# A change to a kernel

A Trainium2 kernel in raw Bass. Each change is traced through the code before it is run; then its result is given, and at the end why.

## The inputs

From the reference program:

~~~python
kernel_name = 'mk_seq_postln_d1_jaxref_r4_bc0ee2'
~~~

The reference program's inputs, by name, type and shape:

~~~text
L0_attn_x: float32 [4, 512, 1024]
L0_attn_w1: float32 [1024, 1024]
L0_attn_w2: float32 [1024, 1024]
L0_attn_b2: float32 [1024]
L0_attn_sparse_mask: float32 [1024, 1024]
L0_ffn_qweight: int32 [8, 1024, 32]
L0_ffn_lut4: float32 [1024, 16]
L0_ffn_lut8: float32 [1024, 256]
L0_ffn_bias: float32 [1024]
~~~

## The kernel

This version passes the check below. Parts that the changes do not touch are left out, as marked.

~~~python
import numpy as np
from contextlib import ExitStack
import concourse.bass as bass
from concourse import mybir
P = 128
EPS = 1e-5
EST_T = 64.0
LIN_SLOPE, LIN_INTER = 1.0, 0.0
PASS_SIGNALS = ("tokens_copied", "tokens_turned", "tokens_hi", "tokens_lo", "weights_turned", "weights_hi",
                "weights_lo", "half_done", "biased", "summed", "half_stats", "tile_stats", "variance", "rstd",
                "normed", "low_rows_loaded", "compared", "blended")
def pass_semaphores(new, prefix):
    sems = {name: new(f"{prefix}_{name}") for name in PASS_SIGNALS}
    sems["stored"] = [new(f"{prefix}_stored{s}") for s in range(4)]
    return sems
def post_ln_block(nc, x_rows, x_cols, w1, w2_cols, b2, mask, qbits, lut4, lut8, bias, eye, out):
    f32, f32r, bf16 = mybir.dt.float32, mybir.dt.float32r, mybir.dt.bfloat16
    i32, u32, u16 = mybir.dt.int32, mybir.dt.uint32, mybir.dt.uint16
    ALU, ACT = mybir.AluOpType, mybir.ActivationFunctionType
    TOKENS, D = x_rows.shape
    TILES = TOKENS // P
    KB = D // P
    HALF = D // 2
    WORDS = D // 32
    W16 = 2 * WORDS
    LOW_BITS, HIGH_BITS = 4, 8
    RING = 4
    WARM_UP = 12
    MASK_SLOT = KB // 2
    CHUNKS = 2 * KB
    ctx = ExitStack()
    with ctx:
        def sb(name, shape, dt):
            return ctx.enter_context(nc.sbuf_tensor(name, shape, dt))
        def sem(name):
            return ctx.enter_context(nc.semaphore(name))
        mat_hi = sb("mat_hi", [P, KB, D], f32r)
        mat_lo = sb("mat_lo", [P, KB, D], f32r)
        weights = sb("weights", [P, KB, D], f32)
        stage = sb("stage", [P, 3, D], f32)
        split_hi = sb("split_hi", [P, 2, D], f32r)
        split_lo = sb("split_lo", [P, 2, D], f32r)
        row_bc = sb("row_bc", [P, D], f32)
        decode = sb("decode", [P, 2 * D + 3 * D], u16)
        ident = sb("ident", [P, P], f32)
# ... lines 46 to 54 left out
        high_bits = sb("high_bits", [P, TILES], i32)
        flag = sb("flag", [1, 1], i32)
        with ExitStack() as early:
            w2_hi = early.enter_context(nc.sbuf_tensor("w2_hi", [P, KB, D], f32r))
            w2_lo = early.enter_context(nc.sbuf_tensor("w2_lo", [P, KB, D], f32r))
        x1 = sb("x1", [P, TILES, D], f32)
        acc = ctx.enter_context(nc.psum_tensor("acc", [P, 8, HALF], f32))
# ... lines 62 to 66 left out
        STAGE_OF = (0, 2)
# ... lines 68 to 70 left out
        any_high = gate[:, 3 * TILES + 2:3 * TILES + 3]
        one_col = gate[:, 3 * TILES + 3:3 * TILES + 4]
        inv_d, neg_inv_d, eps_col, zero_col = (gate[:, n:n + 1] for n in range(3 * TILES + 4, 3 * TILES + 8))
        norm, half_powers, high = (gate[:, n * TILES:(n + 1) * TILES] for n in range(3))
        def banks(b):
            return acc[:, b:b + 2, :].rearrange("p b n -> p (b n)")
        def permuted(row):
            return row.rearrange("p (w s) -> p s w", s=16)
        w1_loaded = [sem(f"w1_loaded{s}") for s in range(2)]
        w2_first_loaded = [sem(f"w2_first_loaded{t}") for t in range(2)]
        w2_loaded = [sem(f"w2_loaded{s}") for s in range(2)]
        mask_loaded = [sem(f"mask_loaded{s}") for s in range(4)]
        lut_loaded, eye_loaded, q_loaded = sem("lut_loaded"), sem("eye_loaded"), sem("q_loaded")
        b2_loaded, bias_loaded = sem("b2_loaded"), sem("bias_loaded")
# ... lines 85 to 101 left out
        DECODE_COUNT = 12
        DECODED_ALL = DECODE_COUNT * KB
        STEPS = 8
        EARLY = {1: 1, 2: 1, 3: 1, 4: 2, 5: 1, 6: 2, 7: 1, 10: 2, 11: 2, 12: 2, 13: 2, 14: 2, 15: 1}
        EARLY_ALL = sum(EARLY.values())
        WEIGHT_BANKS = (6, 0, 4, 6, 0, 4, 6, 4)
        LATE_TILES = TILES - 2
        def steps_by(j):
            return EARLY_ALL + -(-(STEPS * KB - EARLY_ALL) * min(j + 1, LATE_TILES) // LATE_TILES)
        def blocks_started(first, end):
            return [n // STEPS for n in range(first, end) if n % STEPS == 0]
        HIGH_STEPS = 2 + 2 * HIGH_BITS + 2 * 2 ** HIGH_BITS
        def chunk_done(eng, c):
            r, d = divmod(c, KB)
            if d < KB - 1:
                eng.wait_ge(chunk_used, (KB - 1) * r + d + 1)
            else:
                eng.wait_ge(mix_bank_done, 8 * (r + 1))
        block = ctx.enter_context(nc.Block())
        @block.sync
        def _(sp):
            def load_x_cols(j):
                sp.dma_start(stage[:, 0, :], x_cols[j]).then_inc(x_cols_loaded, 16)
            def load_mask(g):
                if g >= 4:
                    sp.wait_ge(mix_lo_made, g - 3)
                sp.dma_start(weights[:, MASK_SLOT + g % 4, :],
                             mask[g * P:(g + 1) * P, :]).then_inc(mask_loaded[g % 4], 16)
            for c in range(CHUNKS):
# ... lines 131 to 135 left out
                if c == 0:
                    for t in range(2):
                        half = slice(t * HALF, (t + 1) * HALF)
                        sp.dma_start(stage[:, 0, half], w2_cols[0:P, half]).then_inc(w2_first_loaded[t], 16)
                elif c < KB:
                    if c >= 2:
# ... lines 142 to 148 left out
                if c == 11:
                    sp.wait_ge(w2_lo_made, KB + 1)
                    load_x_cols(0)
                    sp.dma_start(stage[:, 2, :], x_rows[0:P, :]).then_inc(x_rows_loaded, 16)
                if c in (12, 13, 14, 15):
                    load_mask(c - 8)
# ... lines 155 to 161 left out
            with sp.Fori(0, TILES // RING) as g:
                for s in range(RING):
                    for t in range(2):
                        j, half = RING * g + s, slice(t * HALF, (t + 1) * HALF)
                        sp.wait_ge(low["normed"], 2 * j + t + 1)
                        sp.dma_start(out[bass.ds(j * P, P), half], weights[:, s, half]).then_inc(low["stored"][s], 16)
            sp.wait_ge(flag_made, 1)
            wanted = nc.sync.value_load(flag[0:1, 0:1], min_val=0, max_val=1)
            for s in range(RING):
                sp.wait_ge(low["stored"][s], 32 * (TILES // RING))
            with nc.sync.If(wanted > 0):
                for b in range(KB):
                    sp.dma_start(stage[:, 2, 0:HIGH_BITS * WORDS].bitcast(i32),
                                 qbits[bass.ds(b * P, P), :, :].rearrange("p n w -> p (n w)")).then_inc(
                                     high_bits_loaded, 16)
                    sp.dma_start(stage[:, 2, 256:512], lut8[bass.ds(b * P, P), :]).then_inc(high_bits_loaded, 16)
                    sp.wait_ge(high_step, HIGH_STEPS * (b + 1))
                for g in range(TILES // RING):
                    for s in range(RING):
                        j = RING * g + s
                        sp.dma_start(stage[:, 2, :], out[bass.ds(j * P, P), :]).then_inc(hi8["low_rows_loaded"], 16)
                        sp.wait_ge(hi8["blended"], j + 1)
                        sp.dma_start(out[bass.ds(j * P, P), :], stage[:, 2, :]).then_inc(hi8["stored"][s], 32)
                        sp.wait_ge(hi8["stored"][s], 32 * g + 32)
        @block.tensor
        def _(pe):
            pe.wait_ge(warm_made, 1)
            for _ in range(WARM_UP):
                nc.tensor.matmul(acc[:, 7, :], junk[:, 0:P], junk[:, 0:HALF], start=True, stop=True)
            def mix_chunk(r, d):
                pe.wait_ge(w1_lo_made, KB * r + d + 1)
                s, start, stop = d % 2, d == 0, d == KB - 1
                for t in range(2):
                    pe.wait_ge(w2_lo_made, d + 2 if d else t + 1)
                    cols = slice(t * HALF, (t + 1) * HALF)
                    for sb_ in range(4):
# ... lines 198 to 200 left out
                        if start:
                            pe.wait_ge(banks_free, 8 * r + 4 * t + sb_ + 1)
                        nc.tensor.matmul(bank, hi, w2_hi[:, d, cols], start=start, stop=False)
                        nc.tensor.matmul(bank, hi, w2_lo[:, d, cols], start=False, stop=False)
                        last = nc.tensor.matmul(bank, lo, w2_hi[:, d, cols], start=False, stop=stop)
                        if stop:
                            last.then_inc(mix_bank_done, 1)
                if not stop:
                    last.then_inc(chunk_used, 1)
            with pe.Fori(0, 2) as r:
                for d in range(KB):
                    mix_chunk(r, d)
            def product_block(b, s, k):
                hi, lo = split_hi[:, s, k * P:(k + 1) * P], split_lo[:, s, k * P:(k + 1) * P]
                for stat, mov, start, stop in ((hi, mat_hi, k == 0, False), (hi, mat_lo, False, False),
                                               (lo, mat_hi, False, k == KB - 1)):
                    for t in range(2):
                        last = nc.tensor.matmul(acc[:, b + t, :], stat, mov[:, k, t * HALF:(t + 1) * HALF],
                                                start=start, stop=stop)
                return last
            def mix_tile(j, p):
                pe.wait_ge(x_lo_made, j + 1)
                for k in range(KB):
                    pe.wait_ge(mix_lo_made, k + 1)
                    last = product_block(2 * p, p, k)
                last.then_inc(mixed, 1)
            pe.wait_ge(banks_free, 20)
            mix_tile(0, 0)
            mix_tile(1, 1)
            with pe.Fori(1, TILES // 2 - 1) as i:
                for p in range(2):
                    pe.wait_ge(mix_biased, 2 * i + p - 1)
                    mix_tile(2 * i + p, p)
            pe.wait_ge(mix_biased, TILES - 3)
            mix_tile(TILES - 2, 0)
            pe.wait_ge(eye_loaded, 16)
            def linear(sems, is_high):
                def turn(source, b, cols):
                    for n, c in enumerate(cols):
                        last = nc.tensor.transpose(acc[:, b + n // 4, (n % 4) * P:(n % 4 + 1) * P],
                                                   source(c), ident[:, :])
                    return last
                def turn_tokens(j, p, b):
                    pe.wait_ge(sems["tokens_copied"], j + 1)
                    turn(lambda k: stage[:, p, k * P:(k + 1) * P], b, range(KB)).then_inc(sems["tokens_turned"], 1)
                def turn_weights(k):
                    if k == 1 and not is_high:
                        pe.wait_ge(mix_biased, TILES - 1)
                    elif k == 2:
                        pe.wait_ge(sems["tokens_lo"], 1)
                    elif k >= 3:
                        pe.wait_ge(sems["weights_lo"], 1 + max(n for n in range(k) if WEIGHT_BANKS[n] == WEIGHT_BANKS[k]))
                    turn(lambda ob: weights[:, ob, k * P:(k + 1) * P], WEIGHT_BANKS[k],
                         range(KB)).then_inc(sems["weights_turned"], 1)
                def linear_tile(j, p):
                    pe.wait_ge(sems["tokens_lo"], j + 1)
                    for t in range(2):
                        cols = slice(t * HALF, (t + 1) * HALF)
                        for k in range(KB):
                            hi, lo = split_hi[:, p, k * P:(k + 1) * P], split_lo[:, p, k * P:(k + 1) * P]
                            nc.tensor.matmul(acc[:, 2 * p + t, :], hi, mat_hi[:, k, cols], start=k == 0, stop=False)
                            nc.tensor.matmul(acc[:, 2 * p + t, :], hi, mat_lo[:, k, cols], start=False, stop=False)
                            last = nc.tensor.matmul(acc[:, 2 * p + t, :], lo, mat_hi[:, k, cols], start=False,
                                                    stop=k == KB - 1)
                        last.then_inc(sems["half_done"], 1)
                turn_tokens(0, 0, 4)
                pe.wait_ge(*((high_step, HIGH_STEPS * KB) if is_high else (decoded, DECODED_ALL)))
                turn_weights(0)
                if not is_high:
                    pe.wait_ge(x_lo_made, TILES)
                    pe.wait_ge(mix_biased, TILES - 2)
                for k in range(KB):
                    if not is_high:
                        product_block(2, 1, k).then_inc(mix_block_used, 1)
                    if k + 1 < KB:
                        turn_weights(k + 1)
                pe.wait_ge(sems["weights_lo"], 1 + max(n for n in range(KB) if WEIGHT_BANKS[n] == 0))
                for k in range(KB):
                    pe.wait_ge(sems["weights_lo"], k + 1)
                    if k == KB - 2:
                        turn_tokens(1, 1, 6)
                    last = product_block(0, 0, k)
                last.then_inc(sems["half_done"], 2)
                turn_tokens(2, 0, 4)
                if not is_high:
                    pe.wait_ge(mix_biased, TILES)
                linear_tile(1, 1)
                turn_tokens(3, 1, 6)
                with pe.Fori(1, TILES // 2 - 1) as i:
                    for p in range(2):
                        pe.wait_ge(sems["summed"], 4 * i + 2 * p - 2)
                        linear_tile(2 * i + p, p)
                        turn_tokens(2 * i + p + 2, p, 4 + 2 * p)
                pe.wait_ge(sems["summed"], 2 * TILES - 6)
                linear_tile(TILES - 2, 0)
                if not is_high:
                    pe.wait_ge(any_made, 1)
                    nc.tensor.matmul(acc[0:1, 4, 0:1], any_high, one_col, start=True,
                                     stop=True).then_inc(flag_counted, 1)
                pe.wait_ge(sems["summed"], 2 * TILES - 4)
                linear_tile(TILES - 1, 1)
            linear(low, False)
            pe.wait_ge(flag_made, 1)
            wanted = nc.tensor.value_load(flag[0:1, 0:1], min_val=0, max_val=1)
            with nc.tensor.If(wanted > 0):
                linear(hi8, True)
        @block.scalar
        def _(act):
            act.wait_ge(consts_made, 2)
            nc.scalar.activation(stats[:, 0, 0:1], half_power, ACT.Gelu)
            def load_q(b):
                act.dma_start(q_low[:, :, :], qbits[bass.ds(b * P, P), 0:LOW_BITS, :]).then_inc(q_loaded, 16)
            def split_mix_rows(g):
                act.wait_ge(banks_free, 8 + 8 * (g // 4) + 4 + g % 4 + 1)
                nc.scalar.activation(mat_hi[:, g, :], weights[:, MASK_SLOT + g % 4, :],
                                     ACT.Copy).then_inc(mix_hi_made, 1)
            for c in range(CHUNKS):
                s, d = c % 2, c % KB
                act.wait_ge(w1_loaded[s], 16 * (c // 2 + 1))
                if c >= 2:
                    chunk_done(act, c - 2)
                nc.scalar.activation(split_hi[:, s, 0:HALF], w1_stage[:, s, :], ACT.Copy).then_inc(w1_hi_made, 1)
                if c == 0:
                    for t in range(2):
                        half = slice(t * HALF, (t + 1) * HALF)
                        act.wait_ge(w2_first_loaded[t], 16)
                        nc.scalar.activation(w2_hi[:, 0, half], stage[:, 0, half], ACT.Copy).then_inc(w2_hi_made, 1)
                    load_q(0)
                    act.dma_start(ident[:, :], eye).then_inc(eye_loaded, 16)
                elif c < KB:
                    act.wait_ge(w2_loaded[s], 16 * ((d + 1) // 2))
                    nc.scalar.activation(w2_hi[:, d, :], stage[:, STAGE_OF[s], :], ACT.Copy).then_inc(w2_hi_made, 1)
                if c == KB + 1:
                    for g in range(4):
                        split_mix_rows(g)
                steps = sum(n for at, n in EARLY.items() if at < c - 2)
                for b in blocks_started(steps, steps + EARLY.get(c - 2, 0)):
                    act.wait_ge(planes_made, b + 1)
                    load_q(b + 1)
            def split_x_cols(j, p):
                act.wait_ge(x_cols_loaded, 16 * j + 16)
                nc.scalar.activation(split_hi[:, p, :], stage[:, 0, :], ACT.Copy).then_inc(x_hi_made, 1)
            for p in range(2):
                chunk_done(act, CHUNKS - 2 + p)
# ... lines 345 to 348 left out
            for b in blocks_started(steps, EARLY_ALL):
                act.wait_ge(planes_made, b + 1)
                load_q(b + 1)
            def gelu(j):
                act.wait_ge(mix_biased, j + 1)
                nc.scalar.activation(x1[:, j, :], x1[:, j, :], ACT.Gelu).then_inc(gelu_done, 1)
            def squares1(j, p, more_rows):
                col = slice(p, p + 1)
                if more_rows:
                    act.wait_ge(residual_done, j + 1)
                    act.dma_start(stage[:, 2, :], x_rows[bass.ds((j + 1) * P, P), :]).then_inc(x_rows_loaded, 16)
                act.wait_ge(mean1, j + 1)
                if j:
                    act.wait_ge(energy_ready, j)
                nc.scalar.activation(junk[:, :], x1[:, j, :], ACT.Square, bias=neg_mean[:, col],
                                     accum_out=sqsum[:, col]).then_inc(squared1, 1)
            def scale1(j, p):
                col = slice(p, p + 1)
                act.wait_ge(shift1, j + 1)
                nc.scalar.activation(x1[:, j, :], x1[:, j, :], ACT.Identity, bias=shift[:, col],
                                     scale=rstd[:, col]).then_inc(x1_ready, 1)
                act.wait_ge(x1_ready, j + 1)
                nc.scalar.activation(junk[:, :], x1[:, j, :], ACT.Square,
                                     accum_out=energy[:, bass.ds(j, 1)]).then_inc(energy_ready, 1)
            for j in range(TILES - 2):
                act.wait_ge(mixed, j + 1)
                split_x_cols(j + 2, j % 2)
                gelu(j)
                if j:
                    scale1(j - 1, (j - 1) % 2)
                squares1(j, j % 2, True)
                for b in blocks_started(steps_by(j - 1), steps_by(j)):
                    if b + 1 < KB:
                        act.wait_ge(planes_made, b + 1)
                        load_q(b + 1)
            def linear(sems, is_high):
                def split_tokens(j, p, b):
                    act.wait_ge(sems["tokens_turned"], j + 1)
                    nc.scalar.activation(split_hi[:, p, :], banks(b), ACT.Copy).then_inc(sems["tokens_hi"], 1)
                def split_weights(k):
                    act.wait_ge(sems["weights_turned"], k + 1)
                    if not is_high:
                        act.wait_ge(mix_block_used, k + 1)
                    nc.scalar.activation(mat_hi[:, k, :], banks(WEIGHT_BANKS[k]),
                                         ACT.Copy).then_inc(sems["weights_hi"], 1)
                if not is_high:
                    act.wait_ge(mixed, TILES - 1)
                split_tokens(0, 0, 4)
                if not is_high:
                    gelu(TILES - 2)
                split_weights(0)
                if not is_high:
                    scale1(TILES - 3, 1)
                split_weights(1)
                if not is_high:
                    squares1(TILES - 2, 0, True)
                split_weights(2)
                split_weights(3)
                if not is_high:
                    scale1(TILES - 2, 0)
                for k in range(4, KB):
                    split_weights(k)
                if not is_high:
                    gelu(TILES - 1)
                split_tokens(1, 1, 6)
                if not is_high:
                    squares1(TILES - 1, 1, False)
                    scale1(TILES - 1, 1)
                def tile(j, p):
                    act.wait_ge(sems["half_done"], 2 * j + 2)
                    split_tokens(j + 2, p, 4 + 2 * p)
                with act.Fori(0, TILES // 2 - 1) as i:
                    for p in range(2):
                        tile(2 * i + p, p)
            linear(low, False)
            act.wait_ge(flag_made, 1)
            wanted = nc.scalar.value_load(flag[0:1, 0:1], min_val=0, max_val=1)
            with nc.scalar.If(wanted > 0):
                linear(hi8, True)
        @block.vector
        def _(dve):
            def make_planes(b, base):
                dve.wait_ge(q_loaded, 16 * b + 16)
                if b:
                    dve.wait_ge(decoded, base)
                q16 = q_low[:, :, :].bitcast(u16)
                for s in range(16):
                    last = nc.vector.tensor_scalar(planes[:, :, s * W16:(s + 1) * W16], q16, 1 << s, None,
                                                   ALU.bitwise_and)
                last.then_inc(planes_made, 1)
                dve.wait_ge(planes_made, b + 1)
                nc.vector.tensor_scalar(bit0_mask, plane0, 0.0, -1.0, ALU.is_gt, ALU.mult).then_inc(decoded, 1)
            def quarter(b, count, q, dest):
                if q in (0, 2):
                    dve.wait_ge(decoded, count)
                for n, to in ((0, dest), (1, leaf)):
# ... lines 445 to 447 left out
                    last = nc.vector.tensor_scalar(to.bitcast(u32), bit0_mask.bitcast(u32),
                                                   lut_flip[:, b, leaf_no:leaf_no + 1],
                                                   lut[:, b, 2 * leaf_no:2 * leaf_no + 1].bitcast(u32),
                                                   ALU.bitwise_and, ALU.bitwise_xor)
                last.then_inc(decoded, 1)
                dve.wait_ge(decoded, count + 1)
                nc.vector.copy_predicated(dest, planes[:, 1, :], leaf).then_inc(decoded, 1)
            def merge(count, plane, dest, other):
                dve.wait_ge(decoded, count)
                nc.vector.copy_predicated(dest, planes[:, plane, :], other).then_inc(decoded, 1)
            def decode_step(n):
                b, step = divmod(n, STEPS)
                base, dest = DECODE_COUNT * b, weights[:, b, :]
                tmp, tmp2 = ((weights[:, b + 1, :], weights[:, b + 2, :]) if n < EARLY_ALL
                             else (x1[:, TILES - 2, :], x1[:, TILES - 1, :]))
                if step == 0:
                    make_planes(b, base)
                elif step == 1:
                    quarter(b, base + 1, 0, dest)
                elif step == 2:
                    quarter(b, base + 3, 1, tmp)
                elif step == 3:
                    merge(base + 5, 2, dest, tmp)
                elif step == 4:
                    quarter(b, base + 6, 2, tmp)
                elif step == 5:
                    quarter(b, base + 8, 3, tmp2)
                elif step == 6:
                    merge(base + 10, 2, tmp, tmp2)
                else:
                    merge(base + 11, 3, dest, tmp)
            def mask_mix_banks(r, t, sb_):
                dve.wait_ge(mask_loaded[sb_], 16 * (r + 1))
                dve.wait_ge(mix_bank_done, 8 * r + 4 * t + sb_ + 1)
                rows = weights[:, MASK_SLOT + sb_, t * HALF:(t + 1) * HALF]
                nc.vector.tensor_tensor(rows, acc[:, 4 * t + sb_, :], rows, ALU.mult).then_inc(banks_free, 1)
            def mix_lo(g):
                dve.wait_ge(mix_hi_made, g + 1)
                nc.vector.tensor_tensor(mat_lo[:, g, :], weights[:, MASK_SLOT + g % 4, :],
                                        mat_hi[:, g, :].bitcast(f32), ALU.subtract).then_inc(mix_lo_made, 1)
            def w2_lo_of(d, slot, cols):
                nc.vector.tensor_tensor(w2_lo[:, d, cols], stage[:, slot, cols], w2_hi[:, d, cols].bitcast(f32),
                                        ALU.subtract).then_inc(w2_lo_made, 1)
            def x_lo(j, p):
                dve.wait_ge(x_hi_made, j + 1)
                nc.vector.tensor_tensor(split_lo[:, p, :], stage[:, 0, :], split_hi[:, p, :].bitcast(f32),
                                        ALU.subtract).then_inc(x_lo_made, 1)
            step = 0
            for c in range(CHUNKS):
                s, d = c % 2, c % KB
                dve.wait_ge(w1_hi_made, c + 1)
                nc.vector.tensor_tensor(split_lo[:, s, 0:HALF], w1_stage[:, s, :],
                                        split_hi[:, s, 0:HALF].bitcast(f32), ALU.subtract).then_inc(w1_lo_made, 1)
                if c == 0:
                    for t in range(2):
# ... lines 503 to 532 left out
            def bias_mix(j, p):
                if j < TILES - 1:
                    dve.wait_ge(mixed, j + 1)
                else:
                    dve.wait_ge(mix_block_used, KB)
                dve.wait_ge(b2_loaded, 16)
                nc.vector.tensor_tensor(x1[:, j, :], banks(2 * p), row_bc[:, :], ALU.add).then_inc(mix_biased, 1)
            def residual(j, p):
                dve.wait_ge(gelu_done, j + 1)
                dve.wait_ge(x_rows_loaded, 16 * j + 16)
                nc.vector.scalar_tensor_tensor(x1[:, j, :], x1[:, j, :], 1.0, stage[:, 2, :], ALU.mult, ALU.add,
                                               accum_out=zsum[:, p:p + 1]).then_inc(residual_done, 1)
            for j in range(TILES - 2):
                bias_mix(j, j % 2)
                for n in range(steps_by(j - 1), steps_by(j)):
                    if n == steps_by(j - 1) + 1:
                        residual(j, j % 2)
                    decode_step(n)
            def linear(sems, is_high):
                def copy_tokens(j, p):
                    if not is_high:
                        dve.wait_ge(x1_ready, j + 1)
                    nc.vector.tensor_copy(stage[:, p, :].rearrange("p (s w) -> p s w", s=16),
                                          permuted(x1[:, j, :])).then_inc(sems["tokens_copied"], 1)
                def tokens_lo(j, p, b):
                    dve.wait_ge(sems["tokens_hi"], j + 1)
                    nc.vector.tensor_tensor(split_lo[:, p, :], banks(b), split_hi[:, p, :].bitcast(f32),
                                            ALU.subtract).then_inc(sems["tokens_lo"], 1)
                def weights_lo(k):
                    dve.wait_ge(sems["weights_hi"], k + 1)
                    nc.vector.tensor_tensor(mat_lo[:, k, :], banks(WEIGHT_BANKS[k]), mat_hi[:, k, :].bitcast(f32),
                                            ALU.subtract).then_inc(sems["weights_lo"], 1)
                def add_bias(j, s):
                    nc.vector.tensor_tensor(weights[:, s, :], x1[:, j, :], row_bc[:, :],
                                            ALU.add).then_inc(sems["biased"], 1)
                if not is_high:
                    dve.wait_ge(decoded, DECODED_ALL)
                    dve.wait_ge(x_lo_made, TILES)
                copy_tokens(0, 0)
                copy_tokens(1, 1)
                if not is_high:
                    bias_mix(TILES - 2, 0)
                tokens_lo(0, 0, 4)
                weights_lo(0)
                if not is_high:
                    residual(TILES - 2, 0)
                dve.wait_ge(sems["tokens_turned"], 1)
                copy_tokens(2, 0)
                for k in range(1, KB):
                    weights_lo(k)
                if not is_high:
                    bias_mix(TILES - 1, 1)
                    residual(TILES - 1, 1)
                tokens_lo(1, 1, 6)
                dve.wait_ge(sems["weights_turned"], KB)
                dve.wait_ge(bias_loaded, 16)
                if not is_high:
                    dve.wait_ge(x1_ready, 2)
                add_bias(0, 0)
                add_bias(1, 1)
                def tile(j, s, split_next, copy_next, stored):
                    p = s % 2
                    for t in range(2):
                        half = slice(t * HALF, (t + 1) * HALF)
                        dve.wait_ge(sems["half_done"], 2 * j + t + 1)
                        if t == 0:
                            dve.wait_ge(sems["biased"], j + 1)
                        nc.vector.tensor_tensor(weights[:, s, half], acc[:, 2 * p + t, :], weights[:, s, half],
                                                ALU.add).then_inc(sems["summed"], 1)
                        if t == 0 and copy_next:
                            dve.wait_ge(sems["tokens_turned"], j + 2)
                            copy_tokens(j + 3, 1 - p)
                        dve.wait_ge(sems["summed"], 2 * j + t + 1)
                        nc.vector.bn_stats(halves[:, t, :], weights[:, s, half]).then_inc(sems["half_stats"], 1)
                    dve.wait_ge(sems["half_stats"], 2 * j + 2)
                    if split_next:
                        tokens_lo(j + 2, p, 4 + 2 * p)
                    nc.vector.bn_aggr(moments[:, p, :], halves[:, :, :].rearrange("p a b -> p (a b)")).then_inc(
                        sems["tile_stats"], 1)
                    if split_next:
                        if stored is not None:
                            dve.wait_ge(sems["stored"][(s + 2) % RING], stored)
                        add_bias(j + 2, (s + 2) % RING)
                    dve.wait_ge(sems["rstd"], j + 1)
                    for t in range(2):
                        rows = weights[:, s, t * HALF:(t + 1) * HALF]
                        nc.vector.tensor_scalar(rows, rows, moments[:, p, 0:1], rstd[:, p:p + 1],
                                                ALU.subtract, ALU.mult).then_inc(sems["normed"], 1)
                    if is_high:
                        rows = weights[:, s, :].bitcast(i32)
                        kept = stage[:, 2, :].bitcast(i32)
                        dve.wait_ge(sems["normed"], 2 * j + 2)
                        dve.wait_ge(sems["low_rows_loaded"], 16 * j + 16)
                        nc.vector.tensor_tensor(rows, rows, kept, ALU.bitwise_xor).then_inc(sems["compared"], 1)
                        dve.wait_ge(sems["compared"], j + 1)
                        nc.vector.scalar_tensor_tensor(kept, rows, high_bits[:, bass.ds(j, 1)], kept,
                                                       ALU.bitwise_and, ALU.bitwise_xor).then_inc(sems["blended"], 1)
                for s in range(RING):
                    tile(s, s, True, True, 32 if s >= 2 else None)
                with dve.Fori(1, TILES // RING - 1) as g:
                    for s in range(RING):
                        tile(RING * g + s, s, True, True, 32 * g + (32 if s >= 2 else 0))
                for s in range(RING):
                    tile(TILES - RING + s, s, s < 2, s < 1, 32 * (TILES // RING - 1))
                    if s == 1 and not is_high:
                        decide()
            def decide():
                dve.wait_ge(high_made, 1)
                nc.vector.tensor_scalar(high_bits[:, :], high, -1.0, None, ALU.mult)
                nc.vector.reduce_max(any_high, high, mybir.AxisListType.X).then_inc(any_made, 1)
                dve.wait_ge(flag_counted, 1)
                nc.vector.tensor_scalar(flag[0:1, 0:1], acc[0:1, 4, 0:1], 0.0, None, ALU.is_gt).then_inc(flag_made, 1)
            linear(low, False)
            dve.wait_ge(flag_made, 1)
            wanted = nc.vector.value_load(flag[0:1, 0:1], min_val=0, max_val=1)
            with nc.vector.If(wanted > 0):
                for s in range(RING):
                    dve.wait_ge(low["stored"][s], 32 * (TILES // RING))
                q_high = stage[:, 2, 0:HIGH_BITS * WORDS].bitcast(u16).rearrange("p (n w) -> p n w", n=HIGH_BITS)
                table = stage[:, 2, 256:512]
                code, bits, hit = stage[:, 1, :], planes[:, 1, :], stage[:, 0, :].bitcast(i32)
                with dve.Fori(0, KB) as b:
                    base = HIGH_STEPS * b
                    dve.wait_ge(high_bits_loaded, 32 * b + 32)
                    row = weights[:, b, :].bitcast(i32)
                    nc.vector.tensor_scalar(row, row, 0, None, ALU.bitwise_and).then_inc(high_step, 1)
                    dve.wait_ge(high_step, base + 1)
                    nc.vector.tensor_scalar(code.bitcast(i32), code.bitcast(i32), 0, None,
                                            ALU.bitwise_and).then_inc(high_step, 1)
                    for n in range(HIGH_BITS):
                        dve.wait_ge(high_step, base + 2 * n + 2)
                        for s in range(16):
                            last = nc.vector.tensor_scalar(bits[:, s * W16:(s + 1) * W16],
                                                           q_high[:, HIGH_BITS - 1 - n, :], s, 1,
                                                           ALU.logical_shift_right, ALU.bitwise_and)
                        last.then_inc(high_step, 1)
                        dve.wait_ge(high_step, base + 2 * n + 3)
                        nc.vector.scalar_tensor_tensor(code, code, 2.0, bits, ALU.mult,
                                                       ALU.add).then_inc(high_step, 1)
                    with dve.Fori(0, 2 ** HIGH_BITS) as k:
# ... lines 673 to 675 left out
                        nc.vector.scalar_tensor_tensor(row, hit, table[:, bass.ds(k, 1)].bitcast(i32), row,
                                                       ALU.bitwise_and, ALU.bitwise_or)
                        nc.vector.tensor_scalar(code, code, -1.0, None, ALU.add).then_inc(high_step, 1)
                dve.wait_ge(high_step, HIGH_STEPS * KB)
                linear(hi8, True)
# ... lines 681 to 692 left out
            def statistics1(j, p):
                col = slice(p, p + 1)
                pool.wait_ge(residual_done, j + 1)
                nc.gpsimd.tensor_tensor(neg_mean[:, col], zsum[:, col], neg_inv_d, ALU.mult).then_inc(mean1, 1)
                pool.wait_ge(squared1, j + 1)
                nc.gpsimd.tensor_tensor(var[:, col], sqsum[:, col], inv_d, ALU.mult).then_inc(var1, 1)
                pool.wait_ge(var1, 2 * j + 1)
                nc.gpsimd.tensor_tensor(var[:, col], var[:, col], eps_col, ALU.add).then_inc(var1, 1)
                pool.wait_ge(var1, 2 * j + 2)
                nc.gpsimd.tensor_tensor(rstd[:, col], var[:, col], minus_half_power, ALU.pow).then_inc(rstd1, 1)
                pool.wait_ge(rstd1, j + 1)
                nc.gpsimd.tensor_tensor(shift[:, col], neg_mean[:, col], rstd[:, col], ALU.mult).then_inc(shift1, 1)
# ... lines 705 to 719 left out
            def linear(sems):
                with pool.Fori(0, TILES // 2) as i:
                    for p in range(2):
                        j, col = 2 * i + p, slice(p, p + 1)
                        pool.wait_ge(sems["tile_stats"], j + 1)
                        nc.gpsimd.tensor_tensor(var[:, col], moments[:, p, 1:2], eps_col,
                                                ALU.add).then_inc(sems["variance"], 1)
                        pool.wait_ge(sems["variance"], j + 1)
                        nc.gpsimd.tensor_tensor(rstd[:, col], var[:, col], minus_half_power,
                                                ALU.pow).then_inc(sems["rstd"], 1)
# ... lines 730 to 734 left out
def kernel(L0_attn_x, L0_attn_w1, L0_attn_w2, L0_attn_b2, L0_attn_sparse_mask, L0_ffn_qweight, L0_ffn_lut4,
# ... lines 736 to 741 left out
    rows = np.ascontiguousarray(x.reshape(tokens, d))
    cols = np.ascontiguousarray(rows.reshape(tokens // P, P, d // P, P).transpose(0, 3, 2, 1)).reshape(
        tokens // P, P, d)
# ... lines 745 to 758 left out
    args = [nc.dram_tensor(f"in_{name}", a.shape, mybir.dt.from_np(a.dtype), kind="ExternalInput").ap()
            for name, a in arrays.items()]
    out = nc.dram_tensor("out_rows", (tokens, d), mybir.dt.float32, kind="ExternalOutput").ap()
# ... lines 762 to 765 left out
~~~

## The check

Each version is built for the chip and then run in the instruction-level simulator with its race detector on. The run must end, and the outputs must be finite and agree with the reference within bounds. A version can fail by a data race, a semaphore race, a deadlock, NaN or inf, wrong values, a read of memory that it has not written, or a refusal by the build. The simulator fills memory that was never written with NaN and refuses most reads of bytes that still belong to an earlier tile.

## Change 1, to the kernel above

~~~diff
--- before.py
+++ after.py
@@ -6,7 +6,7 @@
 EPS = 1e-5
 EST_T = 64.0
 LIN_SLOPE, LIN_INTER = 1.0, 0.0
-PASS_SIGNALS = ("tokens_copied", "tokens_turned", "tokens_hi", "tokens_lo", "weights_turned", "weights_hi",
+PASS_SIGNALS = ("blocks_turned", "tokens_turned", "tokens_hi", "tokens_lo", "weights_turned", "weights_hi",
                 "weights_lo", "half_done", "biased", "summed", "half_stats", "tile_stats", "variance", "rstd",
                 "normed", "low_rows_loaded", "compared", "blended")
 def pass_semaphores(new, prefix):
@@ -25,7 +25,7 @@
     W16 = 2 * WORDS
     LOW_BITS, HIGH_BITS = 4, 8
     RING = 4
-    WARM_UP = 12
+    WARM_UP = 8
     MASK_SLOT = KB // 2
     CHUNKS = 2 * KB
     ctx = ExitStack()
@@ -74,8 +74,16 @@
         norm, half_powers, high = (gate[:, n * TILES:(n + 1) * TILES] for n in range(3))
         def banks(b):
             return acc[:, b:b + 2, :].rearrange("p b n -> p (b n)")
-        def permuted(row):
-            return row.rearrange("p (w s) -> p s w", s=16)
+        def decoded_columns(ob, k):
+            return weights[:, ob, :].rearrange("p (c k) -> p k c", k=KB)[:, k, :]
+        MOVES = 4
+        moved = decode[:, 0:4 * D].bitcast(f32).rearrange("p (s c) -> p s c", s=2)
+        def blocks_in(row):
+            return row.rearrange("p (n f) -> p f n", n=2)
+        def features_by_token(row):
+            return row.rearrange("p (a k c) -> p k a c", a=4, c=32)
+        def turned(row):
+            return row.rearrange("p (k a c) -> p k a c", a=4, c=32)
         w1_loaded = [sem(f"w1_loaded{s}") for s in range(2)]
         w2_first_loaded = [sem(f"w2_first_loaded{t}") for t in range(2)]
         w2_loaded = [sem(f"w2_loaded{s}") for s in range(2)]
@@ -235,23 +243,15 @@
             mix_tile(TILES - 2, 0)
             pe.wait_ge(eye_loaded, 16)
             def linear(sems, is_high):
-                def turn(source, b, cols):
-                    for n, c in enumerate(cols):
-                        last = nc.tensor.transpose(acc[:, b + n // 4, (n % 4) * P:(n % 4 + 1) * P],
-                                                   source(c), ident[:, :])
-                    return last
-                def turn_tokens(j, p, b):
-                    pe.wait_ge(sems["tokens_copied"], j + 1)
-                    turn(lambda k: stage[:, p, k * P:(k + 1) * P], b, range(KB)).then_inc(sems["tokens_turned"], 1)
                 def turn_weights(k):
                     if k == 1 and not is_high:
                         pe.wait_ge(mix_biased, TILES - 1)
-                    elif k == 2:
-                        pe.wait_ge(sems["tokens_lo"], 1)
                     elif k >= 3:
                         pe.wait_ge(sems["weights_lo"], 1 + max(n for n in range(k) if WEIGHT_BANKS[n] == WEIGHT_BANKS[k]))
-                    turn(lambda ob: weights[:, ob, k * P:(k + 1) * P], WEIGHT_BANKS[k],
-                         range(KB)).then_inc(sems["weights_turned"], 1)
+                    for ob in range(KB):
+                        last = nc.tensor.transpose(acc[:, WEIGHT_BANKS[k] + ob // 4, (ob % 4) * P:(ob % 4 + 1) * P],
+                                                   decoded_columns(ob, k), ident[:, :])
+                    last.then_inc(sems["weights_turned"], 1)
                 def linear_tile(j, p):
                     pe.wait_ge(sems["tokens_lo"], j + 1)
                     for t in range(2):
@@ -263,7 +263,6 @@
                             last = nc.tensor.matmul(acc[:, 2 * p + t, :], lo, mat_hi[:, k, cols], start=False,
                                                     stop=k == KB - 1)
                         last.then_inc(sems["half_done"], 1)
-                turn_tokens(0, 0, 4)
                 pe.wait_ge(*((high_step, HIGH_STEPS * KB) if is_high else (decoded, DECODED_ALL)))
                 turn_weights(0)
                 if not is_high:
@@ -274,23 +273,19 @@
                         product_block(2, 1, k).then_inc(mix_block_used, 1)
                     if k + 1 < KB:
                         turn_weights(k + 1)
+                pe.wait_ge(sems["tokens_lo"], 1)
                 pe.wait_ge(sems["weights_lo"], 1 + max(n for n in range(KB) if WEIGHT_BANKS[n] == 0))
                 for k in range(KB):
                     pe.wait_ge(sems["weights_lo"], k + 1)
-                    if k == KB - 2:
-                        turn_tokens(1, 1, 6)
                     last = product_block(0, 0, k)
                 last.then_inc(sems["half_done"], 2)
-                turn_tokens(2, 0, 4)
                 if not is_high:
                     pe.wait_ge(mix_biased, TILES)
                 linear_tile(1, 1)
-                turn_tokens(3, 1, 6)
                 with pe.Fori(1, TILES // 2 - 1) as i:
                     for p in range(2):
                         pe.wait_ge(sems["summed"], 4 * i + 2 * p - 2)
                         linear_tile(2 * i + p, p)
-                        turn_tokens(2 * i + p + 2, p, 4 + 2 * p)
                 pe.wait_ge(sems["summed"], 2 * TILES - 6)
                 linear_tile(TILES - 2, 0)
                 if not is_high:
@@ -382,20 +377,28 @@
                         act.wait_ge(planes_made, b + 1)
                         load_q(b + 1)
             def linear(sems, is_high):
-                def split_tokens(j, p, b):
-                    act.wait_ge(sems["tokens_turned"], j + 1)
-                    nc.scalar.activation(split_hi[:, p, :], banks(b), ACT.Copy).then_inc(sems["tokens_hi"], 1)
+                def move_blocks(p):
+                    for a in range(MOVES):
+                        act.dma_start(moved[:, p, a * D // 4:(a + 1) * D // 4],
+                                      stage[32 * a:32 * a + 32, p, :]).then_inc(sems["tokens_turned"], 16)
+                def split_tokens(j, p):
+                    act.wait_ge(sems["tokens_turned"], 16 * MOVES * j + 16 * MOVES)
+                    nc.scalar.activation(turned(split_hi[:, p, :]), features_by_token(moved[:, p, :]),
+                                         ACT.Copy).then_inc(sems["tokens_hi"], 1)
                 def split_weights(k):
                     act.wait_ge(sems["weights_turned"], k + 1)
                     if not is_high:
                         act.wait_ge(mix_block_used, k + 1)
                     nc.scalar.activation(mat_hi[:, k, :], banks(WEIGHT_BANKS[k]),
                                          ACT.Copy).then_inc(sems["weights_hi"], 1)
+                for p in range(2):
+                    act.wait_ge(sems["blocks_turned"], p + 1)
+                    move_blocks(p)
                 if not is_high:
                     act.wait_ge(mixed, TILES - 1)
-                split_tokens(0, 0, 4)
                 if not is_high:
                     gelu(TILES - 2)
+                split_tokens(0, 0)
                 split_weights(0)
                 if not is_high:
                     scale1(TILES - 3, 1)
@@ -410,16 +413,25 @@
                     split_weights(k)
                 if not is_high:
                     gelu(TILES - 1)
-                split_tokens(1, 1, 6)
+                split_tokens(1, 1)
+                act.wait_ge(sems["blocks_turned"], 3)
+                act.wait_ge(sems["tokens_lo"], 1)
+                move_blocks(0)
                 if not is_high:
                     squares1(TILES - 1, 1, False)
                     scale1(TILES - 1, 1)
-                def tile(j, p):
+                def tile(j, p, more):
                     act.wait_ge(sems["half_done"], 2 * j + 2)
-                    split_tokens(j + 2, p, 4 + 2 * p)
-                with act.Fori(0, TILES // 2 - 1) as i:
+                    split_tokens(j + 2, p)
+                    if more:
+                        act.wait_ge(sems["blocks_turned"], j + 4)
+                        act.wait_ge(sems["tokens_lo"], j + 2)
+                        move_blocks(1 - p)
+                with act.Fori(0, TILES // 2 - 2) as i:
                     for p in range(2):
-                        tile(2 * i + p, p)
+                        tile(2 * i + p, p, True)
+                tile(TILES - 4, 0, True)
+                tile(TILES - 3, 1, False)
             linear(low, False)
             act.wait_ge(flag_made, 1)
             wanted = nc.scalar.value_load(flag[0:1, 0:1], min_val=0, max_val=1)
@@ -549,14 +561,17 @@
                         residual(j, j % 2)
                     decode_step(n)
             def linear(sems, is_high):
-                def copy_tokens(j, p):
+                def turn_blocks(j, p):
                     if not is_high:
                         dve.wait_ge(x1_ready, j + 1)
-                    nc.vector.tensor_copy(stage[:, p, :].rearrange("p (s w) -> p s w", s=16),
-                                          permuted(x1[:, j, :])).then_inc(sems["tokens_copied"], 1)
-                def tokens_lo(j, p, b):
+                    if j >= 2:
+                        dve.wait_ge(sems["tokens_turned"], 16 * MOVES * (j - 1))
+                    nc.vector.transpose(stage[:, p, :], blocks_in(x1[:, j, :])).then_inc(
+                        sems["blocks_turned"], 1)
+                def tokens_lo(j, p):
                     dve.wait_ge(sems["tokens_hi"], j + 1)
-                    nc.vector.tensor_tensor(split_lo[:, p, :], banks(b), split_hi[:, p, :].bitcast(f32),
+                    nc.vector.tensor_tensor(turned(split_lo[:, p, :]), features_by_token(moved[:, p, :]),
+                                            turned(split_hi[:, p, :].bitcast(f32)),
                                             ALU.subtract).then_inc(sems["tokens_lo"], 1)
                 def weights_lo(k):
                     dve.wait_ge(sems["weights_hi"], k + 1)
@@ -568,30 +583,29 @@
                 if not is_high:
                     dve.wait_ge(decoded, DECODED_ALL)
                     dve.wait_ge(x_lo_made, TILES)
-                copy_tokens(0, 0)
-                copy_tokens(1, 1)
+                turn_blocks(0, 0)
+                turn_blocks(1, 1)
                 if not is_high:
                     bias_mix(TILES - 2, 0)
-                tokens_lo(0, 0, 4)
+                tokens_lo(0, 0)
                 weights_lo(0)
                 if not is_high:
                     residual(TILES - 2, 0)
-                dve.wait_ge(sems["tokens_turned"], 1)
-                copy_tokens(2, 0)
+                turn_blocks(2, 0)
                 for k in range(1, KB):
                     weights_lo(k)
                 if not is_high:
                     bias_mix(TILES - 1, 1)
                     residual(TILES - 1, 1)
-                tokens_lo(1, 1, 6)
+                tokens_lo(1, 1)
                 dve.wait_ge(sems["weights_turned"], KB)
                 dve.wait_ge(bias_loaded, 16)
                 if not is_high:
                     dve.wait_ge(x1_ready, 2)
                 add_bias(0, 0)
                 add_bias(1, 1)
-                def tile(j, s, split_next, copy_next, stored):
-                    p = s % 2
+                def tile(j):
+                    p, s = j % 2, j % RING
                     for t in range(2):
                         half = slice(t * HALF, (t + 1) * HALF)
                         dve.wait_ge(sems["half_done"], 2 * j + t + 1)
@@ -599,20 +613,18 @@
                             dve.wait_ge(sems["biased"], j + 1)
                         nc.vector.tensor_tensor(weights[:, s, half], acc[:, 2 * p + t, :], weights[:, s, half],
                                                 ALU.add).then_inc(sems["summed"], 1)
-                        if t == 0 and copy_next:
-                            dve.wait_ge(sems["tokens_turned"], j + 2)
-                            copy_tokens(j + 3, 1 - p)
+                        if t == 0 and j + 3 < TILES:
+                            turn_blocks(j + 3, 1 - p)
                         dve.wait_ge(sems["summed"], 2 * j + t + 1)
                         nc.vector.bn_stats(halves[:, t, :], weights[:, s, half]).then_inc(sems["half_stats"], 1)
                     dve.wait_ge(sems["half_stats"], 2 * j + 2)
-                    if split_next:
-                        tokens_lo(j + 2, p, 4 + 2 * p)
                     nc.vector.bn_aggr(moments[:, p, :], halves[:, :, :].rearrange("p a b -> p (a b)")).then_inc(
                         sems["tile_stats"], 1)
-                    if split_next:
-                        if stored is not None:
-                            dve.wait_ge(sems["stored"][(s + 2) % RING], stored)
-                        add_bias(j + 2, (s + 2) % RING)
+                    if j + 2 < TILES:
+                        tokens_lo(j + 2, p)
+                        if j >= 2:
+                            dve.wait_ge(sems["stored"][(j + 2) % RING], 32 * ((j + 2) // RING))
+                        add_bias(j + 2, (j + 2) % RING)
                     dve.wait_ge(sems["rstd"], j + 1)
                     for t in range(2):
                         rows = weights[:, s, t * HALF:(t + 1) * HALF]
@@ -625,16 +637,11 @@
                         dve.wait_ge(sems["low_rows_loaded"], 16 * j + 16)
                         nc.vector.tensor_tensor(rows, rows, kept, ALU.bitwise_xor).then_inc(sems["compared"], 1)
                         dve.wait_ge(sems["compared"], j + 1)
-                        nc.vector.scalar_tensor_tensor(kept, rows, high_bits[:, bass.ds(j, 1)], kept,
+                        nc.vector.scalar_tensor_tensor(kept, rows, high_bits[:, j:j + 1], kept,
                                                        ALU.bitwise_and, ALU.bitwise_xor).then_inc(sems["blended"], 1)
-                for s in range(RING):
-                    tile(s, s, True, True, 32 if s >= 2 else None)
-                with dve.Fori(1, TILES // RING - 1) as g:
-                    for s in range(RING):
-                        tile(RING * g + s, s, True, True, 32 * g + (32 if s >= 2 else 0))
-                for s in range(RING):
-                    tile(TILES - RING + s, s, s < 2, s < 1, 32 * (TILES // RING - 1))
-                    if s == 1 and not is_high:
+                for j in range(TILES):
+                    tile(j)
+                    if j == TILES - 3 and not is_high:
                         decide()
             def decide():
                 dve.wait_ge(high_made, 1)
~~~

### Trace

1. The diff, hunk by hunk.
 - PASS_SIGNALS: `tokens_copied` becomes `blocks_turned`.
 - WARM_UP goes from 12 to 8 (bank 7).
 - New views: `decoded_columns` over `weights`; `moved` over `decode[:, 0:4*D]`; `blocks_in`, `features_by_token`, `turned`; `permuted` removed.
 - PE: token transposes removed; weight transposes read `decoded_columns(ob, k)`; the `tokens_lo` wait moves from k == 2 to before the product.
 - ACT: `move_blocks` issues four DMAs from `stage` slot p to `moved` slot p, each adding 16 to `tokens_turned`; `split_tokens` reads `moved`; the loop is peeled.
 - DVE: `turn_blocks` transposes 32x32 blocks of x1 into `stage`; `tokens_lo` reads `moved`; the tile loop is unrolled in Python, with the stored wait rewritten.

2. Sizes. CHUNKS = 2 * KB and mask slots up to 15 fit KB = 8, D = 1024, HALF = 512, W16 = 64. `decode[:, 0:4*D]` is 4096 u16, that is 2048 f32 = 2 slots of 1024. `decode` has 5120 u16, so the view is in bounds and no SBUF is added.

3. Is the permutation right? `blocks_in` gives flat index m = 2f + n reading row[512n + f]. After the block transpose, `stage[32a+r, 32B+j]` holds token 32a+j, feature 512(r%2) + 16B + r//2. The DMA maps 32 x 1024 to 128 x 256 in linear order: partition q = 4r + B//8, column 256a + 32(B%8) + j. With k = B%8, `turned` puts it at column 128k + 32a + j. The feature is 16w + s with s = r//2, w = 32(r%2) + 8(q%4) + k. Decoded weights hold that feature at column 64s + w = 32r + 8(q%4) + k = 8q + k. `decoded_columns` picks c*8 + k with c = q. They match.

4. Are the new operands legal? The transpose is SBUF to SBUF with both dimensions multiples of 32. The input is a strided 3-D pattern. The DMA sides are SBUF, each with partitions in dim 0 only, and have 32768 elements each, but shapes [128, 256] and [32, 1024]. Whether the builder accepts differing shapes is not settled by the printed lines. The Trainium skill's DMA page describes DMAs whose sides split their dimensions differently, so hardware does not forbid it. This leaves some build risk.

5. PSUM. k = 0 goes to banks 6-7, k = 1 to 0-1 after `mix_biased` TILES-1, k = 2 to 4-5, no longer holding tokens. Banks 4-7 were drained from the mask mix by `banks_free` 20 and later waits. k = 3 onward keeps its `weights_lo` wait. The flag matmul in bank 4 comes long after the weights. No conflict follows.

6. Does `moved` overwrite live decode planes? DVE waits `decoded` DECODED_ALL before `turn_blocks(0, 0)`, and ACT issues its first DMA after `blocks_turned` 1. In the high pass, `bits` is written after DVE's wait for `half_done` of tile TILES-1, whose matmuls waited for the last `tokens_lo`, which waited for `tokens_hi`; the new DMAs wait for new turns. These uses are ordered.

7. Slot reuse by signals, taken at face value. ACT after `split_tokens(1, 1)` waits `blocks_turned` 3 and `tokens_lo` 1, then moves tile 2 into slot 0. `tile(0)` waits `half_done` 2, splits tile 2, then waits `blocks_turned` 4 and `tokens_lo` 2 and moves tile 3. The middle trip j = 7 waits `blocks_turned` 11 and `tokens_lo` 9 and moves tile 10. `tile(TILES-4)` moves the last tile; `tile(TILES-3, 1, False)` moves none. The number of moves equals TILES. DVE `tile(j)` turns j + 3 after `tokens_turned` 64(j+2), which needs tile j + 1 moved and not a later one. No cycle appears.

8. The stored wait: for j = 2, `stored[0]` >= 32; j = 4, `stored[2]` >= 32; j = 6, `stored[0]` >= 64. Old code gave 32g + (32 if s >= 2), the same values. The last splits with TILES-4 and TILES-3 also agree.

9. Can a `tokens_turned` wait be met by other increments? At the start of ACT's `linear`:
 `for p in range(2): act.wait_ge(sems["blocks_turned"], p + 1); move_blocks(p)`.
 Nothing waits for tile 0's four DMAs before tile 1's four are issued. Eight DMAs can be in flight on one semaphore, total 128. `split_tokens(0, 0)` then waits `16 * MOVES * 0 + 16 * MOVES` = 64, and reads `moved[:, 0, :]`.

10. Does the ACT queue close that? The Trainium skill's page on DMA bandwidth and descriptors says completion is not FIFO per issuing engine, and that two in-flight DMAs sharing one semaphore let a wait pass on the later one's early engine completions, with stale data observed. So 64 may be made of, say, 56 increments from tile 0 and 8 from tile 1. The gelu and `mixed` waits in between concern other work and bound no DMA. The wait is open.

11. The same applies on DVE. `turn_blocks(2, 0)` waits `tokens_turned` >= 64 and then overwrites `stage[:, 0, :]`, the source of tile 0's DMAs, while tile 1's may supply the count. `tokens_lo(0, 0)` before it waits `tokens_hi`, itself behind the same ambiguous 64. Nothing else intervenes.

12. Compare other DMA signals in the kernel: `w1_loaded`, `mask_loaded` and `stored` have one semaphore per slot, while `x_cols_loaded` has its next load issued only after the previous one was consumed. `high_bits_loaded` waits for the full 32 of both loads before more are issued. `tokens_turned` alone lets a partial total be awaited with later DMAs already issued. In the steady state `move_blocks(1 - p)` comes after the wait for the full previous count, so the opening pair is the exposed place.

13. Weighing. The opening pair makes `tokens_turned` >= 64 satisfiable by different increments on the first pass of every run, whatever the timing. The accesses to `moved` and `stage` behind it are exposed as a consequence of the same wait. The shape-changing DMA leaves a smaller risk of refusal at build. Values would be right if the transfers land in order. The forecast is that the race detector reports the semaphore wait first.

Verdict before the run: it fails with a semaphore race (chance of passing: 12 in 100).

### Result

The version failed with a semaphore race.

~~~text
SemaphoreRace: Activation (I-2061) waits for semaphore $153 low_tokens_turned >= 64, which can be met by Activation (I-2048) (incremented it to 16), Activation (I-2049) (incremented it to 32), Activation (I-2050) (incremented it to 48), Activation (I-2051) (incremented it to 64) and also by Activation (I-2053) (incremented it to 80), Activation (I-2054) (incremented it to 96), Activation (I-2055) (incremented it to 112), Activation (I-2056) (incremented it to 128): on hardware the wait may pass after either.
~~~

## Trying a fix

Step 9 found this: the wait for 64 is `split_tokens(0, 0)`, I-2048 to I-2051 are tile 0's moves, and I-2053 to I-2056 are tile 1's. Tile 1's moves must start after tile 0's full count; one wait in the opening loop also covers `turn_blocks(2, 0)`.

~~~diff
--- before.py
+++ after.py
@@ -394,4 +394,6 @@
                 for p in range(2):
                     act.wait_ge(sems["blocks_turned"], p + 1)
+                    if p:
+                        act.wait_ge(sems["tokens_turned"], 16 * MOVES)
                     move_blocks(p)
                 if not is_high:
~~~

Tile 1's increments now follow all 64 of tile 0's, so neither the Activation wait nor the Vector wait can be met by a mixture. Later moves already follow a wait for the full previous count. The new wait needs only DMAs issued just before it, so it closes no cycle. The remaining risk is a hidden fault: how the block transpose reads its strided 3-D input, or an overlap between `moved` and left-out views of `decode`. The permutation checks out on recount, so passing is likely. Chance of passing: 83 in 100.

The patched version passed the check.

The pass confirms that the opening pair on one counter was the fault; the patched version was not run on a chip. The patch cures it but orders more than needed. Tile 1's moves no longer overlap tile 0's, and the Activation queue stands at the new wait, in the high pass too. A semaphore for each slot, in `move_blocks` and its waiters, would keep the overlap. `WARM_UP = 8` was not tested alone.

## Why change 1 failed

The message reports a breach of the rule below, and the Trainium skill's DMA page gives its ground on hardware. A wait for a partial total of DMA increments like these is safe only when each increment it did not count is ordered after the wait, or after the increments it counted.

Before the change, `tokens_turned` rose by 1 at the last transpose of each tile. All those increments came from the tensor queue, whose matmuls complete in program order, so each count named one tile.

On a chip, that page's account of in-flight DMAs sharing a semaphore applies: `moved` could be read early or `stage` overwritten early (not run).

The trace in hindsight. Steps 9 and 10 decided it. Step 11's exposure of `stage` follows from the same counter, and the patched version removes it.

Step 2 is false in "mask slots up to 15": `MASK_SLOT + g % 4` gives 4 to 7. Step 5 holds only through its words "and later waits": by the printed waits, `banks_free` 20 covers banks 0 to 3 of the second round, and banks 4 to 7 need 24, which `mix_tile` reaches through `mix_lo_made` 8, since `split_mix_rows(7)` waits for `banks_free` 24.

Step 12's claim about `x_cols_loaded` rests partly on left-out lines. Step 4's doubt about DMA sides of different shape is settled for the build, since the failing version was built and the patched version, which passed, keeps that DMA.

To carry over. When a change puts several DMAs on one semaphore and awaits a partial total, check whether a later group can be issued before that total has arrived. Show that the full earlier count is awaited before the later group is issued, or give each buffer slot its own semaphore, on which that slot's later groups must keep the same rule.
